# A change to a kernel

A Trainium2 kernel in raw Bass. Each change is traced through the code before it is run; then its result is given, and at the end why.

## The inputs

From the reference program:

~~~python
kernel_name = 'mk_adj_preln_d2_adj_r2_905e27'
~~~

The reference program's inputs, by name, type and shape:

~~~text
x: float32 [3327, 256]
adj: float32 [3327, 3327]
L0_gnn_W: float32 [256, 256]
L0_gnn_b: float32 [256]
L1_gnn_W1: float32 [256, 64]
L1_gnn_W2: float32 [64, 64]
L1_gnn_W3: float32 [256, 64]
L1_gnn_U1: float32 [2, 256, 256]
L1_gnn_U2: float32 [2, 256, 256]
L1_gnn_U3: float32 [2, 256, 256]
L1_gnn_gamma: float32 [256]
L1_gnn_beta: float32 [256]
~~~

## The kernel

This version passes the check below. Parts that the changes do not touch are left out, as marked.

~~~python
import math
import concourse.bass as bass
from concourse.bass import OrderedEngineSet
from concourse import mybir
from contextlib import ExitStack
FP32 = mybir.dt.float32
BF16 = mybir.dt.bfloat16
FP16 = mybir.dt.float16
I32 = mybir.dt.int32
ALU = mybir.AluOpType
ACT = mybir.ActivationFunctionType
AX = mybir.AxisListType
P = 128
N = 3327
D = 256
DA = 64
DC = D // P
NT = (N + P - 1) // P
NP = NT * P
TAIL = N - (NT - 1) * P
HALF = NP // 2
EPS = 1e-5
NUCLEUS = 0.9
DMA = 16
# ... lines 25 to 40 left out
WAYS = (14, 16)
BEST = 8 * max(WAYS)
PICKS = (32, 40)
MOST = max(PICKS)
TAKE = 3.0e38
# ... lines 46 to 51 stand in the diff
OVER = 1.000001
HALVES = ((0, NT // 2), (NT // 2, NT))
TURN_AT = 3
PROJECT_AT = 8
FLIP_AT = (12, 14, 18, 21)
# ... lines 57 to 59 left out
LOGIT_CHUNKS = [(c, min(CHUNK, HALF_N - c)) for c in range(0, HALF_N, CHUNK)]
NL = len(LOGIT_CHUNKS)
LOGITS_EARLY = list(range(min(2, NL)))
LOGITS_LATE = list(range(min(2, NL), NL))
# ... lines 64 to 68 left out
TEAMS = [(k, min(TEAM, NT - k)) for k in range(0, NT, TEAM)]
NTEAM = len(TEAMS)
# ... lines 71 to 74 left out
def graph_layers(nc, x, adj, w0, b0, w1, w2, w3, u1, u2, u3, gamma, beta, out):
    ctx = ExitStack()
    with ctx:
        def sb(name, shape, dt=FP32):
            return ctx.enter_context(nc.sbuf_tensor(name, shape, dt))
        def sem(name):
            return ctx.enter_context(nc.semaphore(name))
# ... lines 82 to 87 left out
        parts = sb("parts", [P, NT, 2 * D + 2], FP16)
        both = sb("both", [P, NT, 2, 2 * D], FP16)
        k_all = sb("k_t", [P, 2, HALF_N])
        y_all = parts[:, :, :].rearrange("p t a -> p (t a)").bitcast(FP32).rearrange("p (t d) -> p t d", t=NT)[:, :, 0:D]
# ... lines 92 to 96 left out
        window_home = sb("window", [P, HEAD + NP + 8])
        window = window_home[:, HEAD:HEAD + NP + 8]
        turned_hi = sb("turned_hi", [P, NT, P], FP16)
        turned_lo = sb("turned_lo", [P, NT, P], FP16)
        scraps = sb("scraps", [P, NP], mybir.dt.uint8)
        terms = scraps[:, 0:N]
# ... lines 103 to 105 left out
        sieve = probs_t[:, HALF:NP]
        flags_row = [sieve[0:1, 0:P], scraps[0:1, 0:4 * P].bitcast(FP32)]
        unread = sieve[:, 0:N // 4 + 1].bitcast(mybir.dt.uint8)[:, 0:N]
# ... lines 109 to 119 left out
        unused = [terms, turned[:, :].bitcast(mybir.dt.uint8)[:, 0:N]]
# ... lines 121 to 127 left out
        s_buf = [s_tile[0], s_tile[1]] + [home[:, c0:c0 + NP // 2].bitcast(BF16).rearrange("p (k q) -> p k q", k=NT)
                                          for home, c0 in ((probs_t, (DC + 1) * D), (window, 0))]
# ... lines 130 to 152 left out
        below_max_all = sb("below_max", [P, 2, 2])
# ... lines 154 to 156 left out
        offsets = row_scalars[:, 0:2]
# ... lines 158 to 182 left out
        sieved = sb("sieved", [P, 2])
# ... lines 184 to 223 left out
        lists = [sieve[:, HALF - 3 * MOST:HALF], scraps[:, N - N % 4 - 12 * MOST:N - N % 4].bitcast(FP32)]
# ... lines 225 to 234 left out
        top = cells[:, 7:8]
# ... lines 236 to 243 left out
        bank = [ctx.enter_context(nc.psum_tensor(f"bank{i}", [P, 512], FP32)) for i in range(4)]
# ... lines 245 to 249 left out
        kept_ps = [bank[0], pv_ps]
        x_in = [sem(f"x_in_{g}") for g in range(NTEAM)]
# ... lines 252 to 292 left out
        team_stored = [sem(f"team_stored_{b}") for b in range(2)]
        queries_out = sem("queries_out")
# ... lines 295 to 303 left out
        logits_copied = [sem(f"logits_copied_{n}") for n in range(2)]
# ... lines 305 to 311 left out
        lo_made = sem("lo_made")
        hi_turned = sem("hi_turned")
        lo_turned = sem("lo_turned")
        pv_done = [sem(f"pv_done_{n}") for n in range(2)]
# ... lines 316 to 324 left out
        q_stored = [sem(f"q_stored_{n}") for n in range(2)]
        s_done = [sem(f"s_done_{n}") for n in range(2)]
        fb_ready = [sem(f"fb_ready_{n}") for n in range(2)]
        fb_turned = [sem(f"fb_turned_{n}") for n in range(2)]
        lead_ready = sem("lead_ready")
# ... lines 330 to 335 stand in the diff
        p_flipped = sem("p_flipped")
        xa_ready = [sem(f"xa_ready_{n}") for n in range(2)]
        y_out = [sem(f"y_out_{n}") for n in range(2)]
        y_done = [sem(f"y_done_{n}") for n in range(2)]
        qk_out = sem("qk_out")
        free_slots = [
# ... lines 342 to 356 left out
            (p_flipped, 1),
            (hi_turned, DMA),
            (lo_turned, DMA),
            *[(xa_ready[n], 2) for n in range(2)],
            *[(y_out[n], 1) for n in range(2)],
# ... lines 362 to 367 stand in the diff
            with eng.Fori(0, NT // 2 - 1) as i:
                for b in range(2):
                    body(i * 2 + b, i, b)
            for b in range(2):
                body(NT - 2 + b, NT // 2 - 1, b)
# ... lines 373 to 388 left out
        def stores_of(g):
            return sum(len(by_half(*TEAMS[f])) for f in range(g % 2, g, 2))
# ... lines 391 to 397 left out
        def is_last(t):
            return isinstance(t, int) and t == NT - 1
        def tile3(buf, t):
            return buf[:, t, :] if isinstance(t, int) else buf[:, bass.ds(t, 1), :].rearrange("p a d -> p (a d)")
        def tile4(buf, t, part):
            if isinstance(t, int):
                return buf[:, t, part, :]
            return buf[:, bass.ds(t, 1), part:part + 1, :].rearrange("p a q d -> p (a q d)")
# ... lines 406 to 413 left out
        def _(sp):
            def spread(v):
                return v.rearrange("(a n) -> a n", a=1).broadcast_to([P, D])
            for g, (t0, n) in enumerate(TEAMS):
# ... lines 418 to 421 left out
            sp.dma_start(xcur[0:TAIL, NT - 1, :], x[(NT - 1) * P:N, :]).then_inc(x_in[NTEAM - 1], DMA)
# ... lines 423 to 427 left out
            def load_u(s):
                for j, u in enumerate((u1, u2, u3)):
# ... lines 430 to 443 left out
            for g, (t0, n) in enumerate(TEAMS):
                if g == NTEAM - 2:
                    for b in range(2):
                        sp.wait_ge(team_stored[b], DMA * stores_of(g + (g + b) % 2))
# ... lines 448 to 450 left out
                for h, k0, k1 in by_half(t0, n):
                    sp.dma_start(q_dram[0, k0:k1].rearrange("t d p -> d t p"),
                                 q_team[g % 2][DA * (1 - h):DA * (2 - h), (k0 - t0) * P:(k1 - t0) * P].rearrange(
                                     "d (t p) -> d t p", p=P)).then_inc(team_stored[g % 2], DMA)
            for q in range(4):
                sp.wait_ge(s_stored[q], DMA * ((NT + 3 - q) // 4 + 1))
            for b in range(2):
                sp.wait_ge(team_stored[b], DMA * stores_of(NTEAM + (NTEAM + b) % 2))
# ... lines 459 to 470 left out
            for t in range(NT):
                if t > 0:
                    sp.wait_ge(pv_done[0], t)
                sp.wait_ge(hi_made, 2 * t + 2)
                sp.dma_start_transpose(turned_hi[:, :, :], natural_hi[:, :]).then_inc(hi_turned, DMA)
# ... lines 476 to 482 stand in the diff
                if t > 0:
                    store_y(t - 1)
                if t == NT - 2:
                    sp.wait_ge(logits_ready[0], NT * NL)
# ... lines 487 to 511 left out
            def load(t, m, b):
                if is_last(t):
# ... lines 514 to 519 left out
                if not is_last(t):
# ... lines 521 to 524 left out
            for k, (t0, t1) in enumerate(PIECES):
# ... lines 526 to 528 left out
            sp.dma_start(out[(NT - 1) * P:N, :], y_all[0:TAIL, NT - 1, :]).then_inc(out_done, DMA)
            sp.wait_ge(out_done, DMA * (len(PIECES) + 1))
        @block.gpsimd
        def _(pool):
# ... lines 533 to 539 left out
            G.memset(parts[:, :, 2 * D:2 * D + 2], 1.0)
# ... lines 541 to 543 left out
            G.memset(offsets[:, 0:1], TOP_BITS * math.log(2.0))
            G.memset(offsets[:, 1:2], -MEAN_LEAST)
# ... lines 546 to 549 left out
            for rank in range(8):
                G.memset(ranks[:, rank:rank + 1], float(rank))
            for slot, (of_t, of_one, way) in enumerate(((0.0, 0.0, -1.0), (0.9, 0.0, 1.0), (0.0, CEILING, 1.0), (-0.1035, 0.0, -1.0))):
# ... lines 553 to 557 left out
            for b in range(2):
                G.memset(natural[b][:, N:NP], 0.0)
            G.memset(window[:, N:NP], 0.0)
# ... lines 561 to 563 left out
            def load_adj(t, m, b):
                pool.wait_ge(adj_flipped, (t - 1) * NA + 8)
                pool.wait_ge(col_added, t + 1)
                if is_last(t):
                    G.memset(natural[b][:, :], 0.0)
                    pool.drain()
                    pool.dma_start(natural[b][0:TAIL, 0:N], adj[(NT - 1) * P:N, :]).then_inc(nat_in[b], DMA)
                else:
                    pool.dma_start(natural[b][:, 0:N], adj[bass.ds(t * P, P), :]).then_inc(nat_in[b], DMA)
            pool.wait_ge(x_in[NTEAM - 2], DMA)
            for t in range(2):
                load_adj(t, 0, t)
            for g, (t0, n) in enumerate(TEAMS):
                pool.wait_ge(high_first, g + 1)
                for t in range(t0, t0 + n):
                    last = G.tensor_tensor(parts[:, t, D:2 * D], x1_all[:, t, :], parts[:, t, 0:D], ALU.subtract)
# ... lines 580 to 585 left out
            for g, (t0, n) in enumerate(TEAMS):
                pool.wait_ge(high_second, g + 1)
                for t in range(t0, t0 + n):
                    last = G.tensor_tensor(parts[:, t, D:2 * D], xcur[:, t, :], parts[:, t, 0:D], ALU.subtract)
                last.then_inc(low_second, 1)
            pool.wait_ge(x1_stored, DMA * NTEAM)
            def diffused_low(t, m, b):
                pool.wait_ge(fb_ready[0], t + 2)
                G.tensor_tensor(tile4(both, tile_of(m, b), 1), xfb[:, :], tile4(both, tile_of(m, b), 0), ALU.subtract).then_inc(lo_ready[0], 1)
            def probs_low(t):
                for c in range(NP // LO_CHUNK):
                    cols = slice(c * LO_CHUNK, (c + 1) * LO_CHUNK)
                    if c > 0:
# ... lines 599 to 604 stand in the diff
                pool.wait_ge(y_out[0], t + 2)
                G.tensor_tensor(y_tile[:, :], y_tile[:, :], tile3(xcur, tile_of(m, b)), ALU.add).then_inc(x_added, 1)
            def few(t, b):
                pool.wait_ge(expo_ready[0], t + 1)
                G.tensor_tensor(whole_row[b], last_cut[b], count_cap[:, :], ALU.mult)
# ... lines 610 to 626 left out
            def twice(two):
                return two.rearrange("p (a d) -> p a d", a=1).broadcast_to([P, 2, 2])
            def pairs(four):
                return four.rearrange("p (a d) -> p a d", a=2)
            def first_bracket(t, m, b):
                ends, whole, minus_slack = lead[:, b, 8:12], found[:, b, 4:5], aims[:, 0:1]
                def offer(r):
                    place = scalar_points[:, 2 * r:2 * r + 1]
                    G.tensor_tensor(span[:, 0:1], minus_slack, found[:, b, 2 * r + 1:2 * r + 2], ALU.subtract)
# ... lines 636 to 648 left out
                G.tensor_tensor(minus_slack, ends_t[:, 0:1], found[:, b, 6:7], ALU.subtract)
# ... lines 650 to 656 left out
                G.tensor_tensor(span[:, :], lead[:, b, 10:12], lead[:, b, 8:10], ALU.subtract)
# ... lines 658 to 673 left out
            def normalise_result(t, m, b):
                y, column = tile3(y_all, tile_of(m, b)), bass.ds(tile_of(m, b), 1)
                pool.wait_ge(y_moments, t + 1)
                G.tensor_tensor(y, y, mean[:, column].broadcast_to([P, D]), ALU.add)
# ... lines 678 to 683 left out
                G.tensor_tensor(y, y, rstd[:, column].broadcast_to([P, D]), ALU.mult)
# ... lines 685 to 691 left out
            def results(t, m, b):
# ... lines 693 to 696 left out
                if not is_last(t):
# ... lines 698 to 700 left out
        def _(act):
# ... lines 702 to 707 left out
            for g, (t0, n) in enumerate(TEAMS):
                if g + 1 < NTEAM:
# ... lines 710 to 714 left out
                A.activation(parts[:, t0:t0 + n, 0:D], x1_all[:, t0:t0 + n, :], ACT.Copy).then_inc(high_first, 1)
# ... lines 716 to 732 left out
            def convolve(tile, after, first=False):
# ... lines 734 to 736 left out
                if after is not None:
# ... lines 738 to 764 left out
            def queries(g):
# ... lines 766 to 769 left out
                if g >= 2:
                    act.wait_ge(team_stored[g % 2], DMA * stores_of(g))
# ... lines 772 to 780 left out
            for g, (t0, n) in enumerate(TEAMS):
                if g + 1 < NTEAM:
# ... lines 783 to 790 left out
                A.activation(parts[:, t0:t0 + n, 0:D], xcur[:, t0:t0 + n, :], ACT.Copy).then_inc(high_second, 1)
                if g >= 2:
                    queries(g - 2)
            turned_x(NTEAM - 1)
            queries(NTEAM - 2)
            queries(NTEAM - 1)
            act.wait_ge(x1_stored, DMA * NTEAM)
            for s in range(2):
                act.drain()
                r0, r1 = DA * s, DA * (s + 1)
                def exponentials(t, b):
                    act.wait_ge(logits_copied[s], t + 1)
                    if s == 1:
                        for j in range(2):
                            A.activation(below_max_all[:, b, j:j + 1], tops[:, b:b + 1], ACT.Identity, scale=-1.0, bias=offsets[:, j:j + 1])
                        act.drain()
                    A.activation(expo[b][:, 0:N], expo[b][:, 0:N], ACT.Exp, bias=neg_max[b],
                                 accum_out=total[b])
                    A.activation(centre[:, :], expo[b][:, N:N + 1], ACT.Relu, bias=neg_least[b])
# ... lines 810 to 821 left out
                def refine(b, r, halved=False):
                    every = sampled(s, r)
                    seen, sample = unused[s][:, 0:-(-N // every)], expo[b][:, 0:N:every]
                    if not halved:
                        A.activation(seen, sample, ACT.Sign, scale=-1.0, bias=tried[b][r], accum_out=signs[:, :])
# ... lines 827 to 829 left out
                    A.activation(seen, sample, ACT.Relu, scale=-1.0, bias=tried[b][r], accum_out=lack[:, :])
# ... lines 831 to 833 left out
                    else:
                        A.activation(neg_count[:, :], signs[:, :], ACT.Copy, scale=-0.5,
                                     bias=-(-(-N // every)) / 2.0 - GUARD / every)
# ... lines 837 to 866 left out
                def high_part(t):
                    act.wait_ge(probs_ready[0], t + 1)
                    act.wait_ge(hi_turned, t * DMA + DMA)
# ... lines 870 to 872 left out
                def attended(t, m, b):
                    act.wait_ge(pv_done[0], t + 1)
                    act.wait_ge(xa_stored[0][b], DMA * (m + 1))
                    A.activation(ht[b][:, :], kept_ps[0][:, 0:D], ACT.Copy, scale=kept_inv[b]).then_inc(xa_ready[0], 1)
                def store_attended(t, m, b):
                    act.wait_ge(xa_ready[0], t + 3)
# ... lines 879 to 887 left out
                def first_step(t, m, b):
# ... lines 889 to 891 left out
                    if before is not None:
# ... lines 893 to 895 left out
                    if before is not None:
# ... lines 897 to 900 left out
                    if before is not None:
# ... lines 902 to 905 left out
                    if before is not None:
# ... lines 907 to 909 left out
                    if before is not None:
# ... lines 911 to 919 left out
                def result_moments(m, b):
# ... lines 921 to 924 left out
                    A.activation(flat(xt[:, :, :]), y, ACT.Square, bias=mean[:, column], accum_out=var[:, column]).then_inc(y_moments, 1)
                def added_result(t, m, b):
                    A.activation(flat(xt[:, :, :]), tile3(y_all, tile_of(m, b)), ACT.Copy, accum_out=y_sum[:, :])
                    result_moments(m, b)
                def step(t, m, b):
                    more = not (isinstance(t, int) and t >= NT - 2)
                    before = None if isinstance(t, int) and t == 0 else (t - 1, m - 1 + b, 1 - b)
                    if is_last(t):
                        act.wait_ge(fb_turned[1], t + 2)
                        A.activation(flat(xfbt[:, :, :]), flip_ps[1][:, :], ACT.Copy).then_inc(last_turned, 1)
                    for g, (k0, n) in enumerate(P_GROUPS):
                        act.wait_ge(p_flipped, t * NG + g + 2)
                        A.activation(probs_t[:, k0 * P:(k0 + n) * P], flip_ps[g % 2][:, 0:n * P], ACT.Copy).then_inc(p_moved, 1)
                    if is_last(t):
# ... lines 939 to 944 left out
                    act.wait_ge(pv_done[1], t + 1)
                    A.activation(ht[b][:, :], pv_ps[:, 0:D], ACT.Copy, scale=kept_inv[b]).then_inc(xa_ready[1], 1)
                    if before is not None and not is_last(t):
# ... lines 948 to 950 left out
                    if before is not None and not is_last(t):
                        added_result(*before)
                    act.drain()
                    if not is_last(t):
                        act.wait_ge(fb_turned[1], t + 2)
                    act.wait_ge(x_turned[1], t + 1)
                    if not is_last(t):
                        A.activation(flat(xfbt[:, :, :]), flip_ps[1][:, :], ACT.Copy)
                    A.activation(flat(xt[:, :, :]), pv_ps[:, D:2 * D], ACT.Copy).then_inc(x_t_ready[1], 1)
                    if not is_last(t):
# ... lines 961 to 963 left out
                    if is_last(t):
                        A.activation(y, lg[0][:, 0:D], ACT.Copy, accum_out=y_sum[:, :]).then_inc(y_out[1], 1)
# ... lines 966 to 981 left out
        def _(pe):
            pe.wait_ge(consts_ready, 1)
            pe.wait_ge(weights_in, DMA * 5)
            def turn_convolved(t):
                pe.wait_ge(conv_out, t + 2)
                pe.wait_ge(proj_out, t + 1)
                for c in range(DC):
                    last = T.transpose(pv_ps[:, c * P:(c + 1) * P], y_tile[:, c * P:(c + 1) * P], ident[:, :])
                last.then_inc(conv_turned, 1)
            def project(t):
                pe.wait_ge(conv_turned_out, t + 1)
                for c in range(DC):
                    last = T.matmul(pv_ps[:, D:2 * D], xt[:, c, :], w0_sb[:, c, :], start=(c == 0), stop=(c == DC - 1))
                last.then_inc(proj_done, 1)
            def multiply_weights():
                for c in range(DC):
                    last = T.transpose(pv_ps[0:DA, c * P:(c + 1) * P], w1_raw[:, c, :], ident[:, :])
                last.then_inc(w1_flipped, 1)
                pe.wait_ge(w1_moved, 1)
                for c in range(DC):
                    last = T.matmul(lg[1][:, CHUNK + c * DA:CHUNK + (c + 1) * DA], w1_turned[:, c * P:(c + 1) * P], w2_raw, start=True, stop=True)
                last.then_inc(w12_done, 1)
            def count_columns():
                pe.wait_ge(col_added, NT + 2)
                for k in range(NT):
                    last = T.matmul(lg[0][:, k:k + 1], col_acc[:, k * P:(k + 1) * P], ones_bf[:, :], start=True, stop=True,
                                    skip_group_check=True)
                last.then_inc(cols_done, 1)
            def flip(tile, g):
# ... lines 1011 to 1016 left out
                for k in range(n):
                    last = T.transpose(view[:, k * P:(k + 1) * P], natural[b][:, (k0 + k) * P:(k0 + k + 1) * P], ident_bf[:, :])
                last.then_inc(adj_flipped, 1)
            def convolve(tile, after, first=False):
# ... lines 1021 to 1023 left out
                for k in range(NT):
# ... lines 1025 to 1030 left out
                    if after is not None and k in FLIP_AT:
                        flip(after, FLIP_AT.index(k))
                    T.matmul(conv_ps[b][:, 0:D], s_buf[q][:, k, :], parts[:, k, 0:D], start=(k == 0), stop=False, skip_group_check=True)
                    last = T.matmul(conv_ps[b][:, 0:D + 1], s_buf[q][:, k, :], parts[:, k, D:2 * D + 1], start=False,
                                    stop=(k == NT - 1), skip_group_check=True)
# ... lines 1036 to 1045 left out
            def query_key(b):
                for c in range(DC):
                    last = T.matmul(flip_ps[1][:, 0:P], flat(wqk[:, c, 1 - b:3 - b, :]), xt[:, c, :], start=(c == 0), stop=(c == DC - 1))
                last.then_inc(qk_step, 1)
            pe.wait_ge(w12_out, 1)
            def turn_x(g):
# ... lines 1052 to 1055 left out
                for j in range(n):
                    for c in range(DC):
                        last = T.transpose(lg[g % 2][:, (c * n + j) * P:(c * n + j + 1) * P], xcur[:, t0 + j, c * P:(c + 1) * P],
# ... lines 1059 to 1061 left out
            for g, (t0, n) in enumerate(TEAMS):
                if g + 1 < NTEAM:
# ... lines 1064 to 1068 left out
                for h, k0, k1 in by_half(t0, n):
                    for c in range(DC):
                        last = T.matmul(flip_ps[g % 2][:, (k0 - t0) * P:(k1 - t0) * P], flat(wqk[:, c, 1 - h:3 - h, :]),
# ... lines 1072 to 1074 left out
            for s in range(2):
                r0, r1 = DA * s, DA * (s + 1)
                def next_logits(chunks):
                    pe.wait_ge(q_in[1][0], DMA * 2)
                    pe.wait_ge(qk_out, NT - 1)
                    for c in chunks:
                        c0, w = LOGIT_CHUNKS[c]
                        pe.wait_ge(logits_used[0], NT * NL + 2)
                        pe.wait_ge(logits_used[1], c + 1)
                        for h in range(2):
                            last = T.matmul(lg[c % 2][:, h * CHUNK:h * CHUNK + w], q_tile[0][DA * h:DA * (h + 1), :],
                                            k_all[DA * h:DA * (h + 1), 1, c0:c0 + w], start=True, stop=True)
                        last.then_inc(logits_ready[1], 1)
                def logits(t, b, uses, chunks):
                    pe.wait_ge(q_in[s][b], DMA * 2 * uses)
                    for c in chunks:
                        c0, w = LOGIT_CHUNKS[c]
                        pe.wait_ge(logits_used[s], t * NL + c + 1)
                        for h in range(2):
                            last = T.matmul(lg[c % 2][:, h * CHUNK:h * CHUNK + w], q_tile[b][DA * h:DA * (h + 1), :],
                                            k_all[DA * h:DA * (h + 1), s, c0:c0 + w], start=True, stop=True)
                        last.then_inc(logits_ready[s], 1)
                def turn_kept(t, b):
                    pe.wait_ge(xa_ready[s], t + 3)
                    if s == 0:
                        pe.wait_ge(y_out[0], t + 1)
                    for c in range(DC):
                        last = T.transpose(pv_ps[:, D + c * P:D + (c + 1) * P], ht[b][:, c * P:(c + 1) * P], ident[:, :])
                    last.then_inc(x_turned[s], 1)
                def diffuse(t, b, uses, kept=None):
# ... lines 1105 to 1107 left out
                    for k in range(NT):
                        if kept is not None and k == KEPT_AT[s]:
                            turn_kept(*kept)
                        for part in range(2):
                            moving = parts[:, k, part * D:(part + 1) * D] if s == 0 else both[:, k, part, :]
# ... lines 1113 to 1130 stand in the diff
                    last.then_inc(fb_turned[s], 1)
                def products(t, begun):
                    for j, turned_part in enumerate((xfbt[:, 0:DC, :], xfbt[:, DC:2 * DC, :], xt[:, :, :])):
                        for c in range(DC):
                            last = T.matmul(pv_ps[:, 0:D], turned_part[:, c, :], u_sb[:, j, c, :],
                                            start=(not begun and j == 0 and c == 0), stop=(j == 2 and c == DC - 1))
                    last.then_inc(y_done[s], 1)
# ... lines 1138 to 1149 stand in the diff
                        turn_kept(t, b)
                    if left(4):
# ... lines 1152 to 1157 stand in the diff
                    if more:
                        logits(t + 2, b, m + 2, LOGITS_EARLY)
                    if is_last(t):
                        pe.wait_ge(fb_ready[1], t + 2)
                        turn_diffused()
                    pe.wait_ge(probs_ready[1], t + 1)
                    for g, (k0, n) in enumerate(P_GROUPS):
                        if is_last(t) and g == 1:
# ... lines 1166 to 1168 left out
                        for k in range(n):
                            last = T.transpose(flip_ps[g % 2][:, k * P:(k + 1) * P],
                                               window[:, (k0 + k) * P:(k0 + k + 1) * P], ident[:, :])
                        last.then_inc(p_flipped, 1)
                        if more and g in LATE_AFTER:
                            logits(t + 2, b, m + 2, [LOGITS_LATE[LATE_AFTER.index(g)]])
                    pe.wait_ge(y_out[1], t + 1)
                    for g, (k0, n) in enumerate(P_GROUPS):
                        if g >= NG - 2:
                            pe.wait_ge(p_moved, t * NG + g + 1)
                        for k in range(k0, k0 + n):
                            last = T.matmul(kept_ps[1][:, 0:D], probs_t[:, k * P:(k + 1) * P], xcur[:, k, :], start=(k == 0),
                                            stop=(k == NT - 1))
                    last.then_inc(pv_done[1], 1)
                    if is_last(t):
# ... lines 1184 to 1190 left out
                def last_result(t, b):
                    def product(j, part):
                        for c in range(DC):
                            last = T.matmul(lg[0][:, 0:D], part[:, c, :], u_sb[:, j, c, :], start=(j == 0 and c == 0),
                                            stop=(j == 2 and c == DC - 1), skip_group_check=True)
# ... lines 1196 to 1200 left out
                    T.matmul(lg[0][:, 0:D], ident[:, :], y_in[:, :], start=False, stop=False, skip_group_check=True)
# ... lines 1202 to 1204 left out
                if s == 0:
                    for c in range(NL - 1):
                        pe.wait_ge(keys_out, NTEAM - 2 + c)
                        logits(0, 0, 1, [c])
                pe.wait_ge(k_mean, s + 1)
                for t in range(2):
                    logits(t, t, 1, [NL - 1] if t == 0 else LOGITS_EARLY + LOGITS_LATE)
                if s == 0:
                    pe.wait_ge(queries_out, NTEAM)
                    pe.wait_ge(low_second, NTEAM)
                else:
                    pe.wait_ge(lo_ready[0], NT + 1)
                diffuse(0, 0, 1)
                if s == 1:
                    pe.wait_ge(xa_in, DMA)
                pe.wait_ge(u_in[s], DMA * 3)
# ... lines 1221 to 1226 stand in the diff
                    for t in range(NT - 4, NT):
                        first_step(t, t // 2, t % 2)
                    pe.wait_ge(qk_out, NT + 1)
                else:
                    tiles_loop(pe, step)
        @block.vector
        def _(dve):
# ... lines 1234 to 1236 left out
            def over_tiles(row, n):
                return row.rearrange("p (a d) -> p a d", a=1).broadcast_to([P, n, D])
# ... lines 1239 to 1250 left out
            def input_moments(g):
                dve.wait_ge(x_in[g], DMA * (2 if g == NTEAM - 1 else 1))
# ... lines 1253 to 1262 left out
            for g in range(NTEAM):
                if g + 1 < NTEAM:
# ... lines 1265 to 1333 left out
            def keys(g):
                t0, n = TEAMS[g]
                dve.wait_ge(projected, g + 1)
                for h, k0, k1 in by_half(t0, n):
                    rows = slice(DA * h, DA * (h + 1))
                    last = V.tensor_scalar(k_all[rows, 0, (k0 - HALF_T * h) * P:(k1 - HALF_T * h) * P],
                                           flip_ps[g % 2][rows, (k0 - t0) * P:(k1 - t0) * P], 1.0, None, ALU.mult, ALU.add,
                                           accum_out=rest[rows, g:g + 1])
                last.then_inc(keys_out, 1)
            V.memset(rest[:, 0:NTEAM], 0.0)
            dve.drain()
            result_moments(0)
            for g in range(NTEAM):
# ... lines 1347 to 1351 left out
                if g + 1 < NTEAM:
# ... lines 1353 to 1356 left out
            keys(NTEAM - 2)
            keys(NTEAM - 1)
            dve.drain()
            def exps(b, c0, c1):
                if isinstance(b, int):
                    return expo_all[:, b, c0:c1]
                return expo_all[:, bass.ds(b, 1), c0:c1].rearrange("p a n -> p (a n)")
            def exps_of_halves(b, c0, c1):
                halves = expo_all[:, :, :].rearrange("p a (h n) -> p a h n", h=2)
                if isinstance(b, int):
                    return halves[:, b, :, c0:c1]
                return halves[:, bass.ds(b, 1), :, c0:c1].rearrange("p a h n -> p (a h) n")
            def below_max(b):
                if isinstance(b, int):
                    return below_max_all[:, b, :]
                return below_max_all[:, bass.ds(b, 1), :].rearrange("p a n -> p (a n)")
            def of_two(buf, b):
                return buf[:, b:b + 1] if isinstance(b, int) else buf[:, bass.ds(b, 1)]
            def found_of(b, c0, c1):
                if isinstance(b, int):
                    return found[:, b, c0:c1]
                return found[:, bass.ds(b, 1), c0:c1].rearrange("p a n -> p (a n)")
# ... lines 1379 to 1382 left out
            for s in range(2):
                def copy_logits(t, b, chunks):
                    for c in chunks:
                        c0, w = LOGIT_CHUNKS[c]
                        dve.wait_ge(logits_ready[s], t * NL + c + 1)
                        V.tensor_scalar(exps_of_halves(b, c0, c0 + w),
                                             lg[c % 2][:, :].rearrange("p (h n) -> p h n", h=2)[:, :, 0:w], 1.0, None, ALU.mult, ALU.max,
                                             accum_out=maxes[:, c:c + 1]).then_inc(logits_used[s], 1)
                def highest(b):
                    dve.drain()
                    if s == 1:
                        V.tensor_reduce(out=of_two(tops, b), in_=maxes[:, :], axis=AX.X, op=ALU.max).then_inc(logits_copied[1], 1)
# ... lines 1395 to 1402 stand in the diff
                def mass_under(b, out):
                    V.scalar_tensor_tensor(out=out, in0=exps(b, 0, N), scalar=cut, in1=exps(b, 0, N),
                                           op0=ALU.is_lt, op1=ALU.mult, accum_out=under[:, :])
                def replace_ends(r):
                    V.copy_predicated(bracket[:, :].rearrange("p (a d) -> p a d", a=2),
                                      which[:, 4 * r:4 * r + 4].rearrange("p (a d) -> p a d", a=2),
                                      points[r].rearrange("p (a d) -> p a d", a=1).broadcast_to([P, 2, 2]))
                    dve.drain()
                def evaluate(b):
                    mass_under(b, terms)
                    dve.drain()
                    V.tensor_tensor(point[:, 1:2], under[:, :], goal, ALU.subtract)
# ... lines 1415 to 1418 left out
                    V.tensor_tensor(reach[:, :], bracket[:, 2:4], bracket[:, 0:2], ALU.subtract)
# ... lines 1420 to 1427 left out
                    V.scalar_tensor_tensor(out=cut, in0=weight[:, :], scalar=reach[:, 0:1], in1=bracket[:, 0:1],
                                           op0=ALU.mult, op1=ALU.add)
                    dve.drain()
                    V.copy_predicated(cut, settled[:, :], bracket[:, 2:3])
                    dve.drain()
                def find_odd(flags, t):
                    if is_last(t):
# ... lines 1435 to 1447 left out
                def keep_flags(b):
                    V.tensor_tensor_scan(csum[:, 1:9], top8[:, :], top8[:, :], mass, ALU.add, ALU.max)
                    dve.drain()
                    V.tensor_scalar(keep8[:, :], csum[:, 0:8], my_target, None, ALU.is_lt)
                    dve.drain()
                def take_picked(b, t):
# ... lines 1454 to 1463 left out
                    V.tensor_tensor(below[:, :], mass, my_target, ALU.is_lt)
                    dve.drain()
                    find_odd(below[:, :], t)
                ways = WAYS[s]
                way = -(-N // ways) if s == 1 else -(-HALF // (ways // 2))
                best = spare[:, 0:ways * 8]
# ... lines 1470 to 1480 stand in the diff
                            for w in range(ways // 2):
                                at_w = h * (ways // 2) + w
                                V.max(out=best[:, at_w * 8:(at_w + 1) * 8], in_=sieve[:, w * way:min((w + 1) * way, c1 - c0)])
                            dve.drain()
                        V.scalar_tensor_tensor(out=mass, in0=under[:, :], scalar=-1.0, in1=my_total, op0=ALU.mult,
                                               op1=ALU.add)
                    else:
                        mass_under(b, window[:, 0:N])
                        dve.drain()
                        V.scalar_tensor_tensor(out=mass, in0=under[:, :], scalar=-1.0, in1=my_total, op0=ALU.mult,
                                               op1=ALU.add)
                        for w in range(ways):
                            V.max(out=best[:, w * 8:(w + 1) * 8], in_=window[:, w * way:min((w + 1) * way, N)])
                        dve.drain()
                    V.max(out=sorted_e[:, 0:8], in_=best)
                    dve.drain()
                    left_over = best
                    for c in range(0, picks - 8, 8):
                        V.match_replace(out=others, in_to_replace=sorted_e[:, c:c + 8], in_values=left_over, imm_value=-1.0)
                        dve.drain()
                        left_over = others
                        V.max(out=sorted_e[:, c + 8:c + 16], in_=others)
                        dve.drain()
                    V.tensor_tensor_scan(prefix[:, 1:picks + 1], sorted_e[:, 0:picks], sorted_e[:, 0:picks], mass, ALU.add, ALU.max)
                    dve.drain()
                    V.tensor_scalar(past, prefix[:, 0:picks], my_target, None, ALU.is_ge)
                    V.scalar_tensor_tensor(out=taken, in0=prefix[:, 0:picks], scalar=my_target, in1=sorted_e[:, 0:picks],
                                           op0=ALU.is_lt, op1=ALU.mult, accum_out=taken_sum[:, :])
                    dve.drain()
                    V.tensor_tensor_reduce(out=junk, in0=past, in1=sorted_e[:, 0:picks], scale=1.0, scalar=0.0,
                                           op0=ALU.mult, op1=ALU.max, accum_out=below[:, :])
                    V.scalar_tensor_tensor(out=astray[:, :], in0=past[:, 0:1], scalar=1.0, in1=past[:, picks - 1:picks],
                                           op0=ALU.add, op1=ALU.subtract)
                    dve.drain()
                    V.tensor_scalar(junk, taken, below[:, :], 0.0, ALU.is_equal, ALU.add, accum_out=tied[:, :])
                    V.tensor_scalar(rest[:, 0:ways], eighths, below[:, :], 0.0,
                                    ALU.is_gt, ALU.add, accum_out=crowded[:, :])
                    dve.drain()
                def flag(ties):
# ... lines 1520 to 1522 left out
                    V.tensor_scalar(equal, ranks[:, :], tied, below[:, :], ALU.is_lt, ALU.mult)
# ... lines 1524 to 1526 left out
                def take_ties(b):
                    if isinstance(b, int):
                        V.match_replace(out=window[:, 0:N], in_to_replace=equal, in_values=exps(b, 0, N), imm_value=TAKE)
                    else:
                        with dve.If(b < 1):
                            V.match_replace(out=window[:, 0:N], in_to_replace=equal, in_values=exps(0, 0, N), imm_value=TAKE)
                        with dve.Else():
                            V.match_replace(out=window[:, 0:N], in_to_replace=equal, in_values=exps(1, 0, N), imm_value=TAKE)
                        dve.end_ifs()
                    dve.drain()
                def take_above(b, ties, c0, c1):
                    V.scalar_tensor_tensor(out=window[:, c0:c1], in0=window[:, c0:c1] if ties else exps(b, c0, c1),
                                           scalar=below[:, :], in1=exps(b, c0, c1), op0=ALU.is_gt, op1=ALU.mult)
                def sum_kept():
                    V.tensor_tensor(kept[:, :], taken_sum[:, :], mass, ALU.add)
                def move_cut(b):
                    V.tensor_scalar(cut, cut, CEILING, None, ALU.min)
                    dve.drain()
                    V.tensor_scalar(weight[:, :], cut, MARGIN, my_slack, ALU.mult, ALU.add)
# ... lines 1546 to 1553 left out
                    V.tensor_scalar(reach[:, 1:2], weight[:, :], under[:, :], cut, ALU.mult, ALU.mult)
                    dve.drain()
                    V.tensor_scalar(reach[:, 1:2], reach[:, 1:2], CEILING, None, ALU.min)
                    V.copy_predicated(cut, which[:, 0:1], reach[:, 0:1])
                    dve.drain()
                    V.copy_predicated(cut, which[:, 1:2], reach[:, 1:2])
                    dve.drain()
                def climb(b):
                    for grow in CLIMB:
# ... lines 1563 to 1566 left out
                        V.scalar_tensor_tensor(out=cut, in0=weight[:, :], scalar=cut, in1=cut, op0=ALU.mult,
# ... lines 1568 to 1573 left out
                    V.copy_predicated(cut, settled[:, :], ceiling[:, :])
                    dve.drain()
                def step(t, m, b):
                    other = 1 - b if isinstance(b, int) else dve.snap(b * -1 + 1)
                    if not is_last(t):
                        copy_logits(t + 1, other, LOGITS_LATE)
                    if s == 0:
                        if not is_last(t):
# ... lines 1582 to 1585 left out
                    else:
                        dve.wait_ge(lead_ready, t + 1)
                        V.tensor_copy(mine[:, :], lead_of(b))
                        if is_last(t):
                            dve.drain()
                        else:
# ... lines 1592 to 1609 stand in the diff
                        dve.nop()
                    with dve.Else():
                        dve.drain()
                        V.memset(tries, TRIES)
                        if s == 0:
                            V.tensor_tensor(astray[:, :], astray[:, :], tied, ALU.subtract)
                            V.tensor_scalar(equal, ranks[:, :], tied, below[:, :], ALU.is_lt, ALU.mult)
# ... lines 1617 to 1621 left out
                            dve.reg_load(left, odd_n[0:1, 0:1])
                        with dve.While(left):
                            move_cut(b)
                            rank(b)
# ... lines 1626 to 1634 left out
                            dve.reg_load(left, again)
                        take_ties(b)
                        take_above(b, True, 0, N)
                        dve.drain()
                        dve.reg_load(left, odd_n[0:1, 0:1])
                        with dve.While(left):
                            climb(b)
                            mass_under(b, window[:, 0:N])
# ... lines 1643 to 1646 left out
                            V.tensor_tensor(below[:, :], mass, my_target, ALU.is_lt)
                            dve.drain()
                            find_odd(below[:, :], t)
                            dve.reg_load(left, odd_n[0:1, 0:1])
                            with dve.While(left):
                                V.max(out=top8[:, :], in_=window[:, 0:N])
# ... lines 1653 to 1655 left out
                                dve.reg_load(left, odd_n[0:1, 0:1])
                            V.scalar_tensor_tensor(out=window[:, 0:N], in0=window[:, 0:N], scalar=0.0, in1=exps(b, 0, N),
                                                   op0=ALU.max, op1=ALU.subtract, accum_out=kept[:, :])
# ... lines 1659 to 1661 left out
                    dve.wait_ge(xa_ready[s], t + 1)
# ... lines 1663 to 1665 left out
                if s == 0:
                    V.tensor_reduce(out=k_sums[:, :], in_=rest[:, 0:NTEAM], axis=AX.X, op=ALU.add)
# ... lines 1668 to 1680 left out
                V.tensor_scalar(k_all[DA:P, s, HALF_N - 1:HALF_N], k_sums[DA:P, :], k_other[DA:P, :], 1.0 / N, ALU.add,
                                ALU.mult).then_inc(k_mean, 1)
                copy_logits(0, 0, [NL - 1] if s == 1 else LOGITS_EARLY + LOGITS_LATE)
                highest(0)
                dve.drain()
                copy_logits(1, 1, LOGITS_EARLY)
                for r in range(EVALS_SCALAR[s]):
                    every = sampled(s, r)
# ... lines 1689 to 1695 stand in the diff
                        step(i * 2 + b, i, b)
                for b in range(2):
                    step(NT - 2 + b, NT // 2 - 1, b)
            dve.wait_ge(x1_in, DMA * len(x1_homes))
            dve.wait_ge(y_centred, NT - 2)
            for t0, t1 in PIECES:
# ... lines 1702 to 1705 left out
                for home, n in x1_homes:
                    c0, c1 = max(t0, h0), min(t1, h0 + n)
                    if c0 < c1:
                        last = V.tensor_tensor(y_all[:, c0:c1, :], y_all[:, c0:c1, :], home[:, c0 - h0:c1 - h0, :], ALU.add)
# ... lines 1710 to 1723 left out
def kernel(**inputs):
# ... lines 1725 to 1733 left out
    args.append(nc.dram_tensor("result", (N, D), FP32, kind="ExternalOutput").ap())
# ... lines 1735 to 1737 left out
~~~

## The check

Each version is built for the chip and then run in the instruction-level simulator with its race detector on. The run must end, and the outputs must be finite and agree with the reference within bounds. A version can fail by a data race, a semaphore race, a deadlock, NaN or inf, wrong values, a read of memory that it has not written, or a refusal by the build. The simulator fills memory that was never written with NaN and refuses most reads of bytes that still belong to an earlier tile. The race detector takes semaphore waits and drains, with what follows from them, as order. Queue order serves between TensorE's matmuls and transposes, except in the row-tile case below; on another engine it does not order a compute instruction's write after an earlier compute instruction's read, whatever the distance. It also counts as data races, when nothing orders them, two engines on one PSUM bank and 32-partition quadrant, reads included; two matmuls from different row tiles of one tiling mode into one bank and quadrant; and two Pool instructions in which different Q7 cores both read or both write the same 16 partitions, the cores being counted from each operand's start partition. A wait on an engine's compute instruction covers its earlier compute instructions. Most reads of SBUF or PSUM bytes last written under another tensor's name are refused, padding included.

## Change 1, to the kernel above

~~~diff
--- before.py
+++ after.py
@@ -46,6 +46,7 @@
 MARGIN = 10.0
 TRIES = 4.0
 KEPT_AT = (10, 20)
+LOGITS_AT = 18
 LATE_AFTER = (1, 3)
 LO_CHUNK = HALF // 2
 HEAD = LO_CHUNK // 2
@@ -330,6 +331,7 @@
         first_counted = sem("first_counted")
         x_added = sem("x_added")
         y_added = sem("y_added")
+        sieves = sem("sieves")
         last_turned = sem("last_turned")
         lo_ready = [sem(f"lo_ready_{n}") for n in range(2)]
         logits_used = [sem(f"logits_used_{n}") for n in range(2)]
@@ -362,6 +364,7 @@
             *[(y_done[n], 1) for n in range(2)],
             (qk_out, 1),
             (y_added, 1),
+            (lo_made, 1),
         ]
         V, A, G, T = nc.vector, nc.scalar, nc.gpsimd, nc.tensor
         def tiles_loop(eng, body):
@@ -476,7 +479,7 @@
                 if t + 4 < NT:
                     sp.wait_ge(logits_ready[0], (t + 3) * NL)
                     load_q(0, t // 2 + 2, t % 2)
-                sp.wait_ge(lo_made, t + 1)
+                sp.wait_ge(lo_made, t + 2)
                 sp.dma_start_transpose(turned_lo[:, :, :], natural_lo[:, :]).then_inc(lo_turned, DMA)
                 if t + 1 < NT:
                     move_flags(t + 1)
@@ -599,6 +602,8 @@
                         pool.drain()
                     if c % 2 == 0:
                         pool.wait_ge(hi_made, t * 2 + c // 2 + 1)
+                    if c in (1, 2) and not is_last(t):
+                        pool.wait_ge(sieves, t * 2 + c + 2)
                     last = G.tensor_tensor(natural_lo[:, cols], window[:, cols], natural_hi[:, cols], ALU.subtract)
                 last.then_inc(lo_made, 1)
             def add_x(t, m, b):
@@ -1113,18 +1118,22 @@
                             last = T.matmul(s_ps[:, 0:width], s_tile[b][:, k, :], moving,
                                             start=(k == 0 and part == 0), stop=(k == NT - 1 and part == 1))
                     last.then_inc(s_done[s], 1)
-                def attend(t):
-                    pe.wait_ge(xa_ready[0], t + 2)
-                    for p, (turned_p, ready) in enumerate(((turned_hi, hi_turned), (turned_lo, lo_turned))):
-                        if is_last(t):
-                            next_logits(((0, 1), (2,))[p])
-                        pe.wait_ge(ready, t * DMA + 2 * DMA)
-                        for k in range(NT):
-                            for part in range(2):
-                                last = T.matmul(kept_ps[0][:, 0:D], turned_p[:, k, :], parts[:, k, part * D:(part + 1) * D],
-                                                start=(p == 0 and k == 0 and part == 0),
-                                                stop=(p == 1 and k == NT - 1 and part == 1))
-                    last.then_inc(pv_done[0], 1)
+                def attend(t, p, late=None):
+                    if p == 0:
+                        pe.wait_ge(xa_ready[0], t + 2)
+                    turned_p, ready = ((turned_hi, hi_turned), (turned_lo, lo_turned))[p]
+                    if is_last(t):
+                        next_logits(((0, 1), (2,))[p])
+                    pe.wait_ge(ready, t * DMA + 2 * DMA)
+                    for k in range(NT):
+                        if late is not None and k == LOGITS_AT:
+                            logits(*late)
+                        for part in range(2):
+                            last = T.matmul(kept_ps[0][:, 0:D], turned_p[:, k, :], parts[:, k, part * D:(part + 1) * D],
+                                            start=(p == 0 and k == 0 and part == 0), stop=(p == 1 and k == NT - 1 and part == 1),
+                                            skip_group_check=True)
+                    if p == 1:
+                        last.then_inc(pv_done[0], 1)
                 def turn_diffused():
                     for c in range(2 * DC):
                         last = T.transpose(flip_ps[1][:, c * P:(c + 1) * P], xfb[:, c * P:(c + 1) * P], ident[:, :])
@@ -1138,12 +1147,10 @@
                 def first_step(t, m, b):
                     def left(n):
                         return not isinstance(t, int) or t + n < NT
-                    attend(t)
-                    if left(3):
-                        logits(t + 3, 1 - b, m + 2 + b, LOGITS_LATE)
                     pe.wait_ge(fb_ready[0], t + 2)
                     pe.wait_ge(qk_out, t + 1)
                     turn_diffused()
+                    attend(t, 1, (t + 3, 1 - b, m + 2 + b, LOGITS_LATE) if left(3) else None)
                     if left(1):
                         diffuse(t + 1, 1 - b, m + 1 + b, kept=(t, b))
                     else:
@@ -1152,6 +1159,8 @@
                         logits(t + 4, b, m + 3, LOGITS_EARLY)
                     pe.wait_ge(x_t_ready[0], t + 1)
                     query_key(b)
+                    if left(1):
+                        attend(t + 1, 0)
                     products(t, False)
                 def step(t, m, b):
                     more = not (isinstance(t, int) and t >= NT - 2)
@@ -1221,6 +1230,7 @@
                 if s == 0:
                     logits(2, 0, 2, LOGITS_EARLY + LOGITS_LATE)
                     logits(3, 1, 2, LOGITS_EARLY)
+                    attend(0, 0)
                     with pe.Fori(0, NT // 2 - 2) as i:
                         for b in range(2):
                             first_step(i * 2 + b, i, b)
@@ -1395,8 +1405,7 @@
                         return
                     V.tensor_reduce(out=top[:, :], in_=maxes[:, :], axis=AX.X, op=ALU.max)
                     dve.drain()
-                    V.tensor_tensor(below_max(b), offsets[:, :], top.broadcast_to([P, 2]), ALU.subtract).then_inc(
-                        logits_copied[0], 1)
+                    V.tensor_scalar(below_max(b), offsets[:, :], top, None, ALU.subtract).then_inc(logits_copied[0], 1)
                 picks = PICKS[s]
                 cut = cuts[s]
                 dump = (unread, terms)[s]
@@ -1470,11 +1479,13 @@
                 eighths = best.rearrange("p (w e) -> p w e", e=8)[:, :, 7]
                 others = rest[:, 0:ways * 8]
                 past, taken, junk = [lists[s][:, k * MOST:k * MOST + picks] for k in range(3)]
-                def rank(b):
+                def rank(b, told=False):
                     if s == 0:
                         for h, (c0, c1) in enumerate(((0, HALF), (HALF, N))):
-                            V.scalar_tensor_tensor(out=sieve[:, 0:c1 - c0], in0=exps(b, c0, c1), scalar=cut, in1=exps(b, c0, c1),
-                                                   op0=ALU.is_lt, op1=ALU.mult, accum_out=sieved[:, h:h + 1])
+                            last = V.scalar_tensor_tensor(out=sieve[:, 0:c1 - c0], in0=exps(b, c0, c1), scalar=cut, in1=exps(b, c0, c1),
+                                                          op0=ALU.is_lt, op1=ALU.mult, accum_out=sieved[:, h:h + 1])
+                            if told:
+                                last.then_inc(sieves, 1)
                             dve.drain()
                             if h == 1:
                                 V.tensor_scalar(under[:, :], sieved[:, 0:1], sieved[:, 1:2], None, ALU.add)
@@ -1592,18 +1603,20 @@
                             highest(other)
                         evaluate(b)
                         dve.wait_ge(p_flipped, t * NG + 1)
-                    rank(b)
+                    rank(b, s == 0)
                     flag(s == 1).then_inc(flags_ready[s], 1)
                     if s == 1:
                         take_ties(b)
                     else:
-                        dve.wait_ge(lo_turned, t * DMA + DMA)
-                        take_above(b, False, 0, N // 2)
+                        dve.wait_ge(lo_made, t + 1)
+                        take_above(b, False, N // 2, N)
                     sum_kept()
                     dve.wait_ge(flags_in[s], DMA * (t + 1))
                     V.tensor_reduce(out=odd_n[:, :], in_=flags_row[s][0:1, 0:TAIL if is_last(t) else P], axis=AX.X, op=ALU.max)
                     dve.drain()
-                    take_above(b, s == 1, 0 if s == 1 else N // 2, N)
+                    if s == 0:
+                        dve.wait_ge(lo_turned, t * DMA + DMA)
+                    take_above(b, s == 1, 0, N if s == 1 else N // 2)
                     left = dve.alloc_register(nc.get_next_instruction_name() + "_left")
                     dve.reg_load(left, odd_n[0:1, 0:1])
                     with dve.If(dve.snap(left) < 1):
@@ -1689,7 +1702,10 @@
                     dve.wait_ge(tried_ready, 2 * s + r + 1)
                     V.tensor_scalar(dump[:, 0:-(-N // every)], expo[0][:, 0:N:every], tried[0][r], None, ALU.is_lt, ALU.add,
                                     accum_out=lower_count).then_inc(counted, 1)
-                if s == 1:
+                if s == 0:
+                    for b in range(2):
+                        dve.wait_ge(team_stored[b], DMA * stores_of(NTEAM + (NTEAM + b) % 2))
+                else:
                     dve.wait_ge(lo_turned, DMA * (NT + 1))
                 with nc.Fori(0, NT // 2 - 1, engines=OrderedEngineSet([dve.engine]), head_slot={dve.engine: 0}) as i:
                     with dve.Fori(0, 2) as b:
~~~

### Trace

1. The hunks in order.
   - `LOGITS_AT = 18`: a constant.
   - `sieves`: a new semaphore.
   - `(lo_made, 1)`: one credit at the start.
   - SP: waits `lo_made` t+2 instead of t+1.
   - Pool `probs_low`: chunks 1 and 2 wait on `sieves`.
   - PE: `attend` is split by p, with late logits inside p=1.
   - PE `first_step`: `turn_diffused` goes ahead of `attend(t, 1)`, and `attend(t + 1, 0)` comes before `products(t)`. `attend(0, 0)` precedes the loop.
   - DVE `highest`: one `tensor_scalar` replaces a broadcast `tensor_tensor`.
   - DVE `rank(b, told)`: increments `sieves` twice.
   - DVE step, s=0: the upper window half is written first after `lo_made`, and the lower half after `flags_in` and `lo_turned`.
   - DVE, s=0: a wait on `team_stored` before the loop.

2. Sizes. N=3327 gives NT=26, NP=3328, HALF=1664, LO_CHUNK=832, HEAD=416 and four Pool chunks. HALF_N is not printed. `LATE_AFTER` pairs two groups with the late logit chunks, which agrees with NL=4.

3. The `lo_made` counts. The credit makes the value t+2 once `probs_low(t)` has finished. SP's `sp.wait_ge(lo_made, t + 2)` asks for that: 2 at t=0, 15 at t=13, 27 at t=25. DVE asks t+1: 1 at t=0 (the credit), 2 at t=1 (tile 0 done). The engine that gives the credits is left out. The other entries of the list work the same way, and every wait still names a full count. This closes.

4. The `sieves` counts. DVE's `rank(b, s == 0)` runs once per tile with two increments, so tile u leaves 2u+1 and 2u+2. The retry call `rank(b)` in the While has told=False and adds nothing. Pool for tile t waits 2t+3 at c=1 and 2t+4 at c=2, the two halves of tile t+1. At t=0 these are 3 and 4, at t=24 they are 51 and 52. At t=25 the total is 52 and `not is_last(t)` skips the wait. The counts agree.

5. Does that wait make a circle with DVE? In step t+1, `rank` comes ahead of `dve.wait_ge(lo_made, t + 1)`, so both increments are issued before DVE needs `probs_low(t)`. SP asks for `lo_made` of tile t before `move_flags(t + 1)`, and DVE's `flags_in` wait also follows `rank`. No circle there. What DVE needs from Pool before `rank(t+1)` (`few`) is ordered against `probs_low(t)` in left-out Pool lines. Nothing printed shows the wrong order.

6. May the upper half be written before `lo_turned`? `take_above(b, False, N // 2, N)` writes `window[:, 1663:3327]`. Its readers for tile t-1 are ACT's `high_part` and Pool's subtraction. `lo_made` at t+1 covers every chunk of tile t-1, and those chunks waited for `hi_made` 2(t-1)+1 and 2(t-1)+2. So both readers are finished.
   Where `natural_lo` lies is left out. The HEAD of 416 words suggests window columns -416 to 1248, one chunk behind the reads. On that layout the upper half misses the DMA's source. The lower half [0:1663], which meets it, still waits `lo_turned`, 16·(t+1). The fallback `take_ties`, which writes the whole window, comes after that wait as well.

7. The first trip of the upper half. Formerly it also came after `flags_in`, an SP event that follows SP's `team_stored` waits. That cover is lost by the new order, but `dve.wait_ge(team_stored[b], DMA * stores_of(NTEAM + (NTEAM + b) % 2))` is the very total SP uses. The outgoing query stores are therefore finished before the loop.

8. PE: bank 0. `attend(t, 0)` opens the group with start=True after `xa_ready[0]` t+2, that is, credit 2 plus t copies, so tile t-1 has been read by ACT. Called as `attend(t + 1, 0)` in step t, it waits t+3, the value `turn_kept` already reached in `diffuse`. `attend(t, 1)` continues the same bank with start=False. Between them come `products` in `pv_ps`, the transposes in `flip_ps[1]`, and logits in `lg`. Before the change ACT's `attended` could overlap `turn_diffused` and `products`, so a shared bank would already have collided. `start` clears bits only in its own bank, as the Trainium skill's PSUM page states, so the partial sum survives.

9. PE against SP. `turned_hi` of tile t+1 is loaded after `pv_done[0]` t+1, given by the last matmul of `attend(t, 1)`. That is earlier in PE order than `attend(t + 1, 0)`. `store_y(t - 1)` stands after both transposes of iteration t; it needs `products(t-1)`, which needs only `attend(t, 0)`, hence `hi_turned` of that same iteration. This is no circle.

10. Late logits inside p=1. `logits(t+3, …)` waits `logits_used`; with a credit of two this asks for the early chunks of t+3, copied by DVE around the end of step t+1. That step needs `lo_turned` of tile t and `xa_ready[0]` t+2, meaning tile t-1 attended, neither of which needs `attend(t, 1)`. SP's `logits_ready[0]` (t+3)·NL needs the late logits of t+2, issued inside `attend(t-1, 1)`, or before the loop for t=0.

11. The last tile. `attend(25, 0)` runs in step 24 with `next_logits((0, 1))`, waiting `qk_out` 25: credit plus tiles 0 to 23, and `query_key` of 24 already issued. The q load depends on `logits_ready[0]` 26·NL, whose last chunks go in `attend(22, 1)`. This closes.

12. Does ACT need `products(t)` before `high_part(t+1)`, or `attended(t)` before `fb_ready` of t? Either would deadlock. The order inside `first_step` of ACT is left out. For data, `products(t-1)` still precedes `turn_kept(t)`, so `x_turned` still covers the reads of `xfbt`.

13. `V.tensor_scalar(below_max(b), offsets[:, :], top, None, ALU.subtract)` gives offsets minus top, with `top` an FP32 [P,1] operand after a drain. Same value, legal form.

14. Weighing: no printed line gives a race or wrong value. The remaining risk is a deadlock from hidden ACT or Pool order. The riskiest new access is the early upper-half write of `window`, closed by `dve.wait_ge(lo_made, t + 1)` and, for the first tile, by the `team_stored` wait. The forecast is a pass.

Verdict before the run: it passes the check (chance of passing: 69 in 100).

### Result

The version passed the check. It also gave the right result on a Trainium2 chip.

## Why change 1 passed

A near version failed with a data race:

~~~text
RaceCondition: Single-core race (core 0)
WRITE(window) without proper synchronization with prior op READ(window) that updates team_stored_1 to 64, but this WRITE only waited on team_stored_1 >= 48. The prior op is SDMA packets on HWDGE queue of SP (qSPDynamicHW) engines 0,1,2,3,4,5,6,7,8,9,10,11,12,13,14,15 (#52 on engine 0).
Prior Instruction I-132 :  SP DMACopy wait:S[queries_out]>=6 out=[dt.float32@q_scratch_set+163840:[[128, 64], [8192, 4], [1, 128]]] in=[dt.float32@window_set+2976:[[3752, 64], [128, 4], [1, 128]]] queue=qSPDynamicHW mode=Copy oob_is_err=True cce_op=AluOpType.bypass single_packet=False ant_dge_precooked=False  update:S[team_stored_1]+=16
[cut]
~~~

From that version to this one:

~~~diff
--- before.py
+++ after.py
@@ -1703,5 +1703,8 @@
                     V.tensor_scalar(dump[:, 0:-(-N // every)], expo[0][:, 0:N:every], tried[0][r], None, ALU.is_lt, ALU.add,
                                     accum_out=lower_count).then_inc(counted, 1)
-                if s == 1:
+                if s == 0:
+                    for b in range(2):
+                        dve.wait_ge(team_stored[b], DMA * stores_of(NTEAM + (NTEAM + b) % 2))
+                else:
                     dve.wait_ge(lo_turned, DMA * (NT + 1))
                 with nc.Fori(0, NT // 2 - 1, engines=OrderedEngineSet([dve.engine]), head_slot={dve.engine: 0}) as i:
~~~

The riskiest place is the first upper-half write, `take_above(b, False, N // 2, N)`, window columns 1663 to 3326. In the kernel before the change it stood after `dve.wait_ge(flags_in[s], DMA * (t + 1))`. The printed SP code moves flags only after its own `team_stored` waits, so that wait likely covered the outgoing query stores. The write now precedes it. At t=0 the new `dve.wait_ge(lo_made, t + 1)` asks for 1, which the credit `(lo_made, 1)` already gives, so it orders nothing.

The near version shows the hole. The DMA's source is `window_set+2976` in rows of 3752. HEAD is 416, so it reads window columns 2560 to 3071, inside the upper half. The output offset 163840 is 20 × 8192, so this is the store of tiles 20 to 23, raising `team_stored_1` to 64; the write had waited only for 48. The write instruction is not printed; this `take_above` is likely the one.

The passing version adds a DVE wait on the same totals SP uses, 64 for that buffer. The deciding rule is the checker's, in the message: a write must be ordered after the DMA that reads the bytes. The Trainium skill's DMA page agrees that the completion count is the order an author has.

The trace in hindsight. The forecast was right. Step 7 decided it: it named the cover lost with `flags_in` and the line that restores it, the near version's message confirms the missing order behind the query store, and the passing repair confirms the line; that `flags_in` had given the cover remains an inference, since the first flag move is not printed. Its totals hold. Step 8 is false in "could overlap `turn_diffused` and `products`": before the change `products(t)` followed `turn_kept`, which waits `xa_ready[0]` at t+3, so `attended` of tile t was already complete; of these two, only the overlap with `turn_diffused` was possible. Step 6 rested on a guessed `natural_lo` layout, and steps 5 and 12 on left-out Pool and ACT lines. The pass settles the doubt about a deadlock for this program.

To carry over. When a buffer write is moved ahead of a wait, check the first trip for readers from an earlier phase that this wait covered indirectly, and whether the replacing wait is already met by a starting credit.
